# A change to a kernel

A Trainium2 kernel in raw Bass. Each change is traced through the code before it is run; then its result is given, and at the end why.

## The inputs

The reference program's inputs, by name, type and shape:

~~~text
x: float32 [4, 512, 512]
itok_BxS_13_99985: int32 [4, 512]
ctx_2048: float32 [4, 512, 512]
mask_Bx1xS2_ff0: float32 [4, 1, 512]
L0_attn_Wl: float32 [512, 640]
L0_attn_bl: float32 [640]
L0_attn_Wr: float32 [512, 640]
L0_attn_br: float32 [640]
L0_attn_conv_w: float32 [4, 1, 640]
L0_attn_conv_b: float32 [640]
L0_attn_Wa: float32 [640, 640]
L0_attn_ba: float32 [640]
L0_attn_Wi: float32 [640, 640]
L0_attn_bi: float32 [640]
L0_attn_lam: float32 [640]
L0_attn_Wo: float32 [640, 512]
L0_attn_bo: float32 [512]
L0_ffn_router_w: float32 [64, 512]
L0_ffn_router_bias: float32 [64]
L0_ffn_gate_w: float32 [64, 128, 512]
L0_ffn_up_w: float32 [64, 128, 512]
L0_ffn_down_w: float32 [64, 512, 128]
L0_ffn_sh_gate_w: float32 [2, 512, 512]
L0_ffn_sh_up_w: float32 [2, 512, 512]
L0_ffn_sh_down_w: float32 [2, 512, 512]
L1_attn_Wq: float32 [512, 512]
L1_attn_Wk: float32 [512, 512]
L1_attn_Wv: float32 [512, 512]
L1_attn_Wo: float32 [512, 512]
L1_ffn_ln1_w: float32 [512]
L1_ffn_ln2_w: float32 [512]
L1_ffn_kv_d_w: float32 [512, 128]
L1_ffn_q_d_w: float32 [512, 128]
L1_ffn_k_u_w: float32 [128, 256]
L1_ffn_v_u_w: float32 [128, 512]
L1_ffn_q_u_w: float32 [128, 256]
L1_ffn_rope_k_w: float32 [512, 256]
L1_ffn_rope_q_w: float32 [128, 256]
L1_ffn_o_w: float32 [512, 512]
L1_ffn_sh_gate: float32 [512, 256]
L1_ffn_sh_up: float32 [512, 256]
L1_ffn_sh_down: float32 [256, 512]
L1_ffn_r_gate: float32 [7, 512, 256]
L1_ffn_r_up: float32 [7, 512, 256]
L1_ffn_r_down: float32 [7, 256, 512]
L1_ffn_router_w: float32 [512, 7]
L1_ffn_router_b: float32 [7]
~~~

## The kernel

This version passes the check below. Parts that the changes do not touch are left out, as marked.

~~~python
from contextlib import ExitStack, contextmanager
import numpy as np
import concourse.bass as bass
from concourse import mybir
P = 128
B, S, D = 4, 512, 512
TOKENS = B * S
TILES = TOKENS // P
KD = D // P
HID = 640
KH = HID // P
EPS = 1e-5
F32 = mybir.dt.float32
BF16 = mybir.dt.bfloat16
I32 = mybir.dt.int32
U32 = mybir.dt.uint32
ALU = mybir.AluOpType
ACT = mybir.ActivationFunctionType
AX_X = mybir.AxisListType.X
VECTORS = ["bl", "br", "conv_b", "ba", "bi", "lam", "w0", "w1", "w2", "w3"]
class Steps:
    def __init__(self, engine, semaphore):
        self.engine, self.semaphore, self.n = engine, semaphore, 0
    def after(self, instruction):
        self.n += 1
        instruction.then_inc(self.semaphore, 1)
        self.engine.wait_ge(self.semaphore, self.n)
    def restart(self):
# ... lines 29 to 39 stand in the diff
    with ExitStack() as stage:
        yield stage
    nc.all_engine_barrier()
def col(v, name, m):
    i = VECTORS.index(name) * KH + m
    return v[:, i:i + 1]
def rglru_layer(nc, d, x1, c_scale, c_quant, route):
    with stage_of(nc) as ctx:
        def sb(name, shape, dt=F32):
            return ctx.enter_context(nc.sbuf_tensor("A_" + name, shape, dt))
        def sem(name):
            return stage_semaphore(nc, ctx, "A_" + name)
        wl, wr = sb("wl", [P, KD, HID]), sb("wr", [P, KD, HID])
        wa, wi = sb("wa", [P, KH, HID]), sb("wi", [P, KH, HID])
        wo = sb("wo", [P, KH, D])
        vec = sb("vec", [P, len(VECTORS) * KH])
        half_b = sb("half_b", [P, KH])
        z, s, s2, p, rate = (sb(n, [P, KH]) for n in ("z", "s", "s2", "p", "rate"))
# ... lines 58 to 69 left out
        ps = ctx.enter_context(nc.psum_tensor("A_ps", [P, 8, 512], F32))
        E, T = EXPERTS_B, TILES
        tok, tokf, myself = sb("tok", [P, T], I32), sb("tokf", [P, T]), sb("myself", [P, T], I32)
        before, ones, count_up = sb("before", [P, P]), sb("ones", [P, P]), sb("count_up", [P, TILES_B + 1])
# ... lines 74 to 98 left out
        def _(sp):
# ... lines 100 to 123 left out
            for b in range(B - 1):
# ... lines 125 to 131 left out
                sp.dma_start(x1[bass.ds(b * S, S), :].rearrange("(t p) n -> p t n", p=P), y[:]).then_inc(out_done, 16)
                sp.dma_start(xrow[:], d["x"][bass.ds(b * S + S, S), :].rearrange("(t p) n -> p t n", p=P)).then_inc(xr_in, 16)
# ... lines 134 to 148 left out
        def _(pool):
# ... lines 150 to 156 left out
            for b in range(B):
# ... lines 158 to 161 left out
                if b == 0:
                    pool.wait_ge(c_amax_ready, 1)
                    nc.gpsimd.partition_all_reduce(c_amax_all[:], c_amax[:, B:B + 1], P, bass.bass_isa.ReduceOp.max).then_inc(c_all_ready, 1)
                    pool.wait_ge(filled, 16)
                    pool.wait_ge(slot_ready, 1)
                    for c in range(T):
                        pool.indirect_dma_start(table, bass.IndirectOffsetOnAxis(ap=slot[:, c:c + 1], axis=0),
# ... lines 169 to 268 left out
        def _(dve):
# ... lines 270 to 310 left out
            def see_c():
                for n in range(B):
                    dve.wait_ge(c_in[n % 2], 16 * (n // 2 + 1))
                    last = nc.vector.tensor_reduce(c_amax[:, n:n + 1], c[n % 2], AX_X, ALU.max, apply_absolute_value=True)
                    last.then_inc(c_seen, 1)
                dve.wait_ge(c_seen, B)
                nc.vector.tensor_reduce(c_amax[:, B:B + 1], c_amax[:, 0:B], AX_X, ALU.max).then_inc(c_amax_ready, 1)
# ... lines 318 to 322 left out
            def quantise_c(b):
                now = c[b % 2]
                dve.wait_ge(c_in[b % 2], 16 * ((B + b) // 2 + 1))
                steps.after(nc.vector.tensor_scalar(now, now, c_scale[:], FP8_MAX, ALU.mult, ALU.min))
                steps.after(nc.vector.tensor_scalar(now, now, -FP8_MAX, None, ALU.max))
                steps.after(nc.vector.tensor_scalar(big.bitcast(I32), now.bitcast(I32), 0x7F800000, None, ALU.bitwise_and))
                steps.after(nc.vector.tensor_scalar(big, big, 2.0 ** -6, ROUND, ALU.max, ALU.mult))
                nc.vector.tensor_tensor(now, now, big, ALU.add).then_inc(c_seen, 1)
# ... lines 331 to 333 left out
                nc.vector.tensor_tensor(cq[:], now, big, ALU.subtract).then_inc(c_ready, 1)
# ... lines 335 to 339 left out
            def slots_of_tokens():
# ... lines 341 to 357 left out
                steps.after(nc.vector.tensor_reduce(slotf[:], slots4[:].rearrange("p e t -> p t e"), AX_X, ALU.add))
# ... lines 359 to 430 left out
def tokenid_expert_layer(nc, d, x1, x2, route):
    with stage_of(nc) as ctx:
        def sb(name, shape, dt=F32):
            return ctx.enter_context(nc.sbuf_tensor("B_" + name, shape, dt))
# ... lines 435 to 440 left out
        ident, power = sb("ident", [P, P]), sb("power", [P, 1])
# ... lines 442 to 446 left out
        ps = ctx.enter_context(nc.psum_tensor("B_ps", [P, 8, 512], F32))
        ident_in, gathered, stored = sem("ident_in"), sems("gathered"), sems("stored")
# ... lines 449 to 455 left out
        def _(sp):
            sp.dma_start(ident[:], d["ident"]).then_inc(ident_in, 16)
        @block.gpsimd
        def _(pool):
            last_token = pool.to_reg(TOKENS - 1)
            def gather(n):
# ... lines 462 to 464 left out
                pool.indirect_dma_start(xg[n % AHEAD][:], None, x1,
                                        bass.IndirectOffsetOnAxis(ap=row[:, n:n + 1], axis=0)).then_inc(gathered[n % AHEAD], 16)
            def scatter(n):
                pool.wait_ge(y_ready, n + 1)
                pool.indirect_dma_start(x2, bass.IndirectOffsetOnAxis(ap=who[:, n:n + 1], axis=0), y[n % AHEAD][:], None,
# ... lines 470 to 506 left out
        def _(pe):
            def turn_x(n):
# ... lines 509 to 511 left out
                for k in range(KD):
                    last = nc.tensor.transpose(ps[:, n % 2, k * P:(k + 1) * P], xg[n % AHEAD][:, k * P:(k + 1) * P], ident[:])
                last.then_inc(x_turned, 1)
            def turn_h(n):
# ... lines 516 to 518 left out
                for k in range(KD):
                    last = nc.tensor.transpose(ps[:, 4 + n % 2, k * P:(k + 1) * P], sq[n % 2][:, k * P:(k + 1) * P], ident[:])
# ... lines 521 to 523 left out
            def first_product(n, e):
# ... lines 525 to 527 left out
                for k in range(KD):
                    last = nc.tensor.matmul(ps[:, 2 + n % 2, :], xgT[n % 2][:, k, :], w[:, bass.ds(e, 1), k, :],
                                            start=(k == 0), stop=(k == KD - 1))
                last.then_inc(product1, 1)
            def second_product(n, e):
# ... lines 533 to 535 left out
                for k in range(KD):
                    last = nc.tensor.matmul(ps[:, 6 + n % 2, :], hT[n % 2][:, k, :], w[:, bass.ds(e, 1), k, :],
                                            start=(k == 0), stop=(k == KD - 1))
                last.then_inc(product2, 1)
            pe.wait_ge(ident_in, 16)
# ... lines 541 to 591 left out
def collect(nc, name, slots, shares, choices, acc, slot_rows, out_rows):
    with ExitStack() as ctx:
        def sb(n, shape, dt=F32):
            return ctx.enter_context(nc.sbuf_tensor(name + n, shape, dt))
# ... lines 596 to 613 left out
        def _(pool):
# ... lines 615 to 618 left out
            for t in range(TILES):
                for k in range(choices):
                    pool.indirect_dma_start(rows[t][k][:], None, slot_rows,
                                            bass.IndirectOffsetOnAxis(ap=slots[:, t, k:k + 1], axis=0)).then_inc(gathered[t], 16)
# ... lines 623 to 666 left out
def moe_layer(nc, d, x2, acc):
# ... lines 668 to 678 left out
    for n in range(EARLY_STEPS, LATE):
        middle.setdefault((n - EARLY_STEPS) * PAIRS // (LATE - EARLY_STEPS), []).append(n)
    with stage_of(nc) as ctx:
        def sb(name, shape, dt=F32):
            return ctx.enter_context(nc.sbuf_tensor("C_" + name, shape, dt))
# ... lines 684 to 689 left out
        ps = ctx.enter_context(nc.psum_tensor("C_ps", [P, 8, 512], F32))
# ... lines 691 to 697 left out
        ident, before, ones = sb("ident", [P, P]), sb("before", [P, P], BF16), sb("ones", [P, P], BF16)
# ... lines 699 to 732 left out
        def _(sp):
            sp.dma_start(acc[:, 0:4, :], x2[0:S, :].rearrange("(t p) n -> p t n", p=P)).then_inc(x_in[0], 16)
            for n, t in (("ident", ident), ("moe_router", router), ("moe_bias", bias), ("myself", myself)):
# ... lines 736 to 744 left out
            for w, n in zip(w_shared, ("gate", "up")):
# ... lines 746 to 755 left out
        def _(pool):
# ... lines 757 to 762 left out
            for b in range(B):
                pool.wait_ge(address_ready, b + 1)
                for t in range(GROUP):
                    for k in range(K_C):
                        pool.indirect_dma_start(slot_tokens, bass.IndirectOffsetOnAxis(ap=address[:, b, k, t:t + 1], axis=0),
# ... lines 768 to 770 left out
            for q in range(PAIRS):
                if q >= 2:
                    pool.wait_ge(xg_turned, q - 1)
                pool.indirect_dma_start(xg[q % 2][:], None, x2, bass.IndirectOffsetOnAxis(ap=token_of[:, q:q + 1], axis=0)
                                        ).then_inc(gathered[q % 2], 16)
            def collect_rows(t):
                if t >= AHEAD:
                    pool.wait_ge(summed, t - AHEAD + 1)
                for k in range(K_C):
                    pool.indirect_dma_start(row_of(t, k), None, slot_rows,
                                            bass.IndirectOffsetOnAxis(ap=slot_all[:, t, k:k + 1], axis=0)
# ... lines 782 to 785 left out
            def inverse_deviations(first, n):
                pool.wait_ge(var_ready, first + n)
                nc.gpsimd.tensor_tensor(rstd[:, first:first + n], mv[:, first:first + n, 1], power[:, 0:n], ALU.pow
# ... lines 789 to 866 left out
        def _(pe):
            def turn_batch(b):
                pe.wait_ge(x_in[b], 16)
                for k in range(KD):
                    if b * KD + k >= 2:
                        pe.wait_ge(xT_ready, b * KD + k - 1)
                    for t in range(GROUP):
                        last = nc.tensor.transpose(ps[:, 4 + k % 2, t * P:(t + 1) * P],
                                                   acc[:, b * GROUP + t, k * P:(k + 1) * P], ident[:])
# ... lines 876 to 921 left out
            def turn(q):
# ... lines 923 to 927 left out
                for k in range(KD):
                    last = nc.tensor.transpose(ps[:, 4, k * P:(k + 1) * P], xg[q % 2][:, k * P:(k + 1) * P], ident[:])
                last.then_inc(xg_turned, 1)
            def gates(q):
                pe.wait_ge(xgT_ready, q + 1)
                pe.wait_ge(ring_in[q % RING], 16 * (q // RING + 1))
                if q >= 1:
                    pe.wait_ge(hid_ready, q)
                for k in range(KD):
                    for e in (0, 1):
                        last = nc.tensor.matmul(ps[e * CAP:(e + 1) * CAP, 5, 0:2 * F_C], xgT[q % 2][:, k, e * CAP:(e + 1) * CAP],
                                                ring[q % RING][:, e, k * 2 * F_C:(k + 1) * 2 * F_C],
                                                start=(k == 0), stop=(k == KD - 1))
                last.then_inc(gated, 1)
            def turn_hidden(q):
# ... lines 943 to 947 left out
                nc.tensor.transpose(ps[:, 6, 0:P], hid[q % 2][:], ident[:]).then_inc(hid_turned, 1)
# ... lines 949 to 977 left out
            for q in range(-2, PAIRS + 1):
# ... lines 979 to 982 left out
                if 0 <= q + 1 < PAIRS:
                    gates(q + 1)
# ... lines 985 to 993 left out
        def _(dve):
            steps = Steps(dve, dve_step)
            per_choice = [P, K_C, GROUP, E_C]
            def pick(b):
                scores = ps[:, 6 + b % 2, 0:W].rearrange("p (t e) -> p t e", t=GROUP)
                dve.wait_ge(logits_ready, b + 1)
                steps.after(nc.vector.tensor_tensor(biased[:], scores, bias[:].unsqueeze(1).to_broadcast([P, GROUP, E_C]), ALU.add))
                if b >= 1:
                    dve.wait_ge(exp_ready, b)
                nc.vector.tensor_reduce(neg_max[:], scores, AX_X, ALU.max, negate=True).then_inc(max_ready, 1)
# ... lines 1004 to 1009 left out
            def choose(b):
                steps.after(nc.vector.tensor_copy(at[:], best_at[:, :, 0:K_C].rearrange("p t k -> p k t")))
                steps.after(nc.vector.tensor_tensor(chosen[:], count_up[:].unsqueeze(1).unsqueeze(1).to_broadcast(per_choice),
                                                    at[:].unsqueeze(3).to_broadcast(per_choice), ALU.is_equal))
# ... lines 1014 to 1025 left out
            def share_out(b):
                tiles = slice(b * GROUP, (b + 1) * GROUP)
                dve.wait_ge(exp_ready, b + 1)
                steps.after(nc.vector.tensor_tensor(picked[:], chosen[:], expd[b % 2][:].unsqueeze(1).to_broadcast(per_choice), ALU.mult))
                steps.after(nc.vector.tensor_reduce(share[:], picked[:], AX_X, ALU.add))
                steps.after(nc.vector.tensor_reduce(total[:], share[:].rearrange("p k t -> p t k"), AX_X, ALU.add))
                steps.after(nc.vector.reciprocal(total[:], total[:]))
                dve.wait_ge(place_ready, b + 1)
                nc.vector.tensor_tensor(
                    picked[:], chosen[:],
                    ps[:, 6 + b % 2, 0:W].rearrange("p (t e) -> p t e", t=GROUP).unsqueeze(1).to_broadcast(per_choice),
                    ALU.mult).then_inc(placed, 1)
                dve.wait_ge(placed, b + 1)
                steps.after(nc.vector.tensor_reduce(place[:], picked[:], AX_X, ALU.add))
# ... lines 1040 to 1052 left out
                steps.after(nc.vector.tensor_tensor(weight_all[:, tiles, :].rearrange("p t k -> p k t"),
                                                    share[:], total[:].unsqueeze(1).to_broadcast([P, K_C, GROUP]), ALU.mult))
# ... lines 1055 to 1100 left out
            def shifts(part, first, n):
                dve.wait_ge(rstd_ready, part + 1)
                nc.vector.scalar_tensor_tensor(out=shift[:, first:first + n], in0=mv[:, first:first + n, 0], scalar=-1.0,
                                               in1=rstd[:, first:first + n], op0=ALU.mult, op1=ALU.mult).then_inc(shift_ready, n)
# ... lines 1105 to 1185 left out
def window_attention_layer(nc, d, rows, amax_row):
    FIRST, LAST, SLOTS = -3, CHUNKS + 1, 8
    MAXIMA = (3, 3, 3, 3, 2, 2, 0, 0)
    def jobs_of(i):
# ... lines 1190 to 1193 left out
        if n < CHUNKS:
            jobs.append(("project", 2 * n))
        if i % 4 == 0 and i >= 4:
            jobs += [("turn_o", i - 4 + t) for t in range(4)]
        if n < CHUNKS:
            jobs.append(("project", 2 * n + 1))
        if i % 4 >= 2 and (i + 2) // 4 < B:
            jobs += [("values", (i + 2) // 4 * 4 + i % 4 * 2 - 4 + t) for t in (0, 1)]
# ... lines 1202 to 1207 left out
    for i in range(FIRST, LAST + 1):
# ... lines 1209 to 1211 left out
        for at in range(2 * SLOTS):
            many = max(len(pieces), 2 * SLOTS)
            now = [piece for piece in pieces[at * many // (2 * SLOTS):(at + 1) * many // (2 * SLOTS)] if piece]
            pieces_at[i, at] = now
            done_at[(i - FIRST) * 2 * SLOTS + at] = [(kind, n) for kind, n, k in now if kind.startswith("turn") or k == KD - 1]
    def done(i, at, late, *kinds):
        return [(kind, n) for kind, n in done_at.get((i - FIRST) * 2 * SLOTS + at - late, []) if kind in kinds]
    with stage_of(nc) as ctx:
        def sb(name, shape, dt=F32):
            return ctx.enter_context(nc.sbuf_tensor("D_" + name, shape, dt))
        def sem(name):
            return stage_semaphore(nc, ctx, "D_" + name)
        ident, mask = sb("ident", [P, P]), sb("mask", [P, 256])
# ... lines 1225 to 1239 left out
        ps = ctx.enter_context(nc.psum_tensor("D_ps", [P, 8, 512], F32))
        parts_dram = nc.dram_tensor("qk_parts", (8, 3, P, S), BF16).ap()
        ident_in, mask_in, wq_in, wk_in, wv_in, wo_in = (sem(n) for n in ("ident_in", "mask_in", "wq_in", "wk_in", "wv_in", "wo_in"))
# ... lines 1243 to 1254 left out
        evicted = {"turn_x": xT_ready, "project": rest_ready, "values": v_ready, "turn_o": oT_ready, "out": summed}
        block = ctx.enter_context(nc.Block())
        @block.sync
        def _(sp):
# ... lines 1259 to 1264 left out
            def restack(m):
# ... lines 1266 to 1268 left out
                for r, part, count in runs:
                    sp.dma_start(stack[r * DK:(r + count) * DK, c * HC:(c + 1) * HC, :],
                                 parts_dram[m % 8, part:part + count].rearrange("r (e h) t -> (r e) h t", e=DK)
# ... lines 1272 to 1278 left out
            sp.dma_start(ident[:], d["ident"]).then_inc(ident_in, 16)
# ... lines 1280 to 1295 left out
        def _(pool):
# ... lines 1297 to 1306 left out
            def cut(n, s):
                kb, at = s % 4, n * SLOTS + s
                for pair in (0, 1):
                    now = probs[at % 2][:, 2 * pair:2 * pair + 2, :]
                    pool.wait_ge(exp_ready, 2 * at + pair + 1)
                    last = nc.gpsimd.affine_select(now[:, :, 0:P], now[:, :, 0:P], [[0, 2], [1, P]], ALU.is_ge, 0.0, base=0, channel_multiplier=-1)
                    if kb < 3:
                        last = nc.gpsimd.affine_select(now[:, :, P:2 * P], now[:, :, P:2 * P], [[0, 2], [-1, P]], ALU.is_ge, 0.0, base=0,
# ... lines 1315 to 1326 left out
        def _(act):
# ... lines 1328 to 1340 left out
            def keep_v(n):
# ... lines 1342 to 1346 left out
                nc.scalar.copy(v[b % 2][:, t, :, 0:DK],
                               ps[:, number["values", n] % 2, :].rearrange("p (h e) -> p h e", h=HEADS)).then_inc(v_ready, 1)
# ... lines 1349 to 1370 left out
            for i in range(FIRST, LAST + 1):
                for s in range(SLOTS):
                    if 0 <= i < CHUNKS:
                        exponentials(i, s)
                    for at in (2 * s, 2 * s + 1):
                        for kind, n in done(i, at, 2, "project"):
                            middle(n)
                        for kind, n in done(i, at, 0, "turn_x", "project", "values", "turn_o"):
# ... lines 1379 to 1382 left out
                            elif kind == "values":
# ... lines 1384 to 1391 left out
        def _(pe):
            def fill(kind, n, k):
# ... lines 1394 to 1399 left out
                if kind == "turn_x":
                    for c in range(KD):
                        last = nc.tensor.transpose(ps[:, bank, c * P:(c + 1) * P], x[b][:, t, c * P:(c + 1) * P], ident[:])
                    last.then_inc(x_turned, 1)
                elif kind == "turn_o":
                    pe.wait_ge(o_ready, 8 * (b + 1))
                    for c in range(KD):
                        last = nc.tensor.transpose(ps[:, bank, c * P:(c + 1) * P], o[:, t, c * P:(c + 1) * P], ident[:])
# ... lines 1408 to 1416 left out
                elif kind == "values":
# ... lines 1418 to 1429 left out
            def scores_for_max(n, u):
# ... lines 1431 to 1437 left out
                first = 0 if t else 128
                for h in (0, 1):
                    head = c * HC + u % 4 * 2 + h
                    last = nc.tensor.matmul(ps[:, 2 + u % 2, h * 256 + first:(h + 1) * 256], q_stack[0:STACK, head, t * P:(t + 1) * P],
                                            k_stack[0:STACK, head, (t - 1) * P + first:(t + 1) * P],
                                            start=True, stop=True, skip_group_check=True)
                last.then_inc(scores_ready, 1)
            def turn_maxima(n):
                pe.wait_ge(max_ready, 16 * (n + 1))
                nc.tensor.transpose(ps[0:HC * 4, 2, 0:P], maxima[n % 2][:].rearrange("p h t -> p (h t)"), ident[:]).then_inc(max_turned, 1)
# ... lines 1448 to 1477 left out
            def turn_pv(group):
                pe.wait_ge(pv_ready, group + 1)
                for t in range(4):
                    last = nc.tensor.transpose(ps[:, 7, t * P:(t + 1) * P], pv[:, t * P:(t + 1) * P], ident[:])
                last.then_inc(pv_turned, 1)
            pe.wait_ge(ident_in, 16)
# ... lines 1484 to 1509 left out
        def _(dve):
# ... lines 1511 to 1519 left out
            def maximum(n, u):
                t = u // 4
                first = 0 if t else 128
# ... lines 1523 to 1528 left out
                for h in (0, 1):
                    head = u % 4 * 2 + h
                    now = ps[:, 2 + u % 2, h * 256 + first:(h + 1) * 256]
                    last = nc.vector.tensor_tensor_reduce(
                        now, now, mask[:, first:256],
# ... lines 1534 to 1545 left out
            def keep_o(group):
# ... lines 1547 to 1553 left out
                nc.vector.tensor_tensor(o[:, :, at:at + 4 * DK].rearrange("p t (h e) -> p t h e", h=4),
                                        turned[:, :, :, 0:DK], rden[:].unsqueeze(3).to_broadcast([P, 4, 4, DK]), ALU.mult
# ... lines 1556 to 1565 left out
            def normalise(n):
# ... lines 1567 to 1571 left out
                nc.vector.tensor_reduce(amax_row[:, n:n + 1], row, AX_X, ALU.max, apply_absolute_value=True)
# ... lines 1573 to 1595 left out
                                    rest_of_maxima(i + 1)
                                if s == 7:
                                    low_maxima(i + 1)
                            if s % 4 == 0 and 4 <= slot <= CHUNKS * SLOTS:
                                keep_pv(slot // 4 - 1)
            for kind, n in done(LAST + 1, 0, 2, "out") + done(LAST + 1, 0, 1, "out"):
                normalise(n)
FP8_MAX = 448.0
ROUND = 1.5 * 2.0 ** 20
def fp8_layer(nc, d, x, amax_row, c_scale, c_quant, load_constants):
    with stage_of(nc) as ctx:
        def sb(name, shape, dt=F32):
            return ctx.enter_context(nc.sbuf_tensor("E_" + name, shape, dt))
        def sem(name):
            return stage_semaphore(nc, ctx, "E_" + name)
        ident, ident16 = sb("ident", [P, P]), sb("ident16", [P, P], BF16)
        mask = sb("mask", [P, B, D])
# ... lines 1613 to 1619 stand in the diff
        ps = ctx.enter_context(nc.psum_tensor("E_ps", [P, 4, 512], F32))
        ident_in, mask_in, w_in = (sem(n) for n in ("ident_in", "mask_in", "w_in"))
        amax_ready, all_ready, scale_ready, inverse_ready, ident_ready = (
            sem(n) for n in ("amax_ready", "all_ready", "scale_ready", "inverse_ready", "ident_ready"))
        scaled, raised, xq_ready, turned_ready, xqT_ready, out_ready, masked, summed, var_ready, rstd_ready, shift_ready, y_ready = (
            sem(n) for n in ("scaled", "raised", "xq_ready", "turned_ready", "xqT_ready", "out_ready", "masked", "summed",
                             "var_ready", "rstd_ready", "shift_ready", "y_ready"))
        dve_step, pool_step = sem("dve_step"), sem("pool_step")
        def rows(b):
            return x[:, b * 4:b * 4 + 4, :].rearrange("p t n -> p (t n)")
        block = ctx.enter_context(nc.Block())
        @block.sync
        def _(sp):
            sp.dma_start(ident[:], d["ident"]).then_inc(ident_in, 16)
            for b in range(B):
                sp.dma_start(mask[:, b, :], d["mask"][b].partition_broadcast(P)).then_inc(mask_in, 16)
            for b in range(B):
                sp.dma_start(wq[:, b].rearrange("p k n -> p (k n)"), c_quant[b]).then_inc(w_in, 16)
            load_constants(sp)
        @block.gpsimd
# ... lines 1640 to 1647 stand in the diff
                    pool.wait_ge(var_ready, t + 1)
                    nc.gpsimd.tensor_tensor(rstd[:, t:t + 1], mv[:, t, 1:2], power[:], ALU.pow).then_inc(rstd_ready, 1)
            for b in range(B):
                pool.wait_ge(raised, b + 1)
                if b >= 2:
                    pool.wait_ge(turned_ready, (b - 1) * KD)
                nc.gpsimd.tensor_tensor(xq[b % 2][:].rearrange("p t n -> p (t n)"), work[b % 2][:], big[b % 2][:],
                                        ALU.subtract).then_inc(xq_ready, 1)
                pool.wait_ge(scaled, b + 1)
                for t in range(4):
                    last = nc.gpsimd.tensor_tensor(x[:, b * 4 + t, :], x[:, b * 4 + t, :], mask[:, b, :], ALU.add)
                last.then_inc(masked, 1)
                if b:
                    inverse_deviations(b - 1)
            inverse_deviations(B - 1)
        @block.scalar
        def _(act):
# ... lines 1665 to 1673 left out
                    nc.scalar.copy(xqT[b % 2][:, k, :], turned[:, k, 0:S]).then_inc(xqT_ready, 1)
            def normalise(b):
                for t in range(b * 4, b * 4 + 4):
                    act.wait_ge(shift_ready, t + 1)
                    nc.scalar.activation(x[:, t, :], x[:, t, :], ACT.Identity, bias=shift[:, t:t + 1],
                                         scale=rstd[:, t:t + 1]).then_inc(y_ready, 1)
            act.wait_ge(scale_ready, 1)
            scale_rows(0)
            scale_rows(1)
            keep_turned(0)
            scale_rows(2)
            keep_turned(1)
            scale_rows(3)
            normalise(0)
            keep_turned(2)
            normalise(1)
            keep_turned(3)
            normalise(2)
# ... lines 1692 to 1697 stand in the diff
                for k in range(KD):
                    if b:
                        pe.wait_ge(xqT_ready, (b - 1) * KD + k + 1)
                    for t in range(4):
                        last = nc.tensor.transpose(turned[:, k, t * P:(t + 1) * P], xq[b % 2][:, t, k * P:(k + 1) * P], ident16[:])
                    last.then_inc(turned_ready, 1)
                pe.wait_ge(xqT_ready, (b + 1) * KD)
                pe.wait_ge(w_in, 16 * B)
                for t in range(4):
                    if b:
                        pe.wait_ge(summed, (b - 1) * 4 + t + 1)
                    for k in range(KD):
                        last = nc.tensor.matmul(ps[:, t, :], xqT[b % 2][:, k, t * P:(t + 1) * P], wq[:, b, k, :],
                                                start=(k == 0), stop=(k == KD - 1))
                    last.then_inc(out_ready, 1)
# ... lines 1713 to 1728 stand in the diff
                steps.after(nc.vector.tensor_scalar(w[:], w[:], FP8_MAX, -FP8_MAX, ALU.min, ALU.max))
                if b >= 2:
                    dve.wait_ge(xq_ready, b - 1)
                steps.after(nc.vector.tensor_scalar(g[:].bitcast(I32), w[:].bitcast(I32), 0x7F800000, None, ALU.bitwise_and))
                steps.after(nc.vector.tensor_scalar(g[:], g[:], 2.0 ** -6, ROUND, ALU.max, ALU.mult))
                nc.vector.tensor_tensor(w[:], w[:], g[:], ALU.add).then_inc(raised, 1)
            def sums(b):
                dve.wait_ge(masked, b + 1)
                for i in range(4):
                    t = b * 4 + i
                    dve.wait_ge(out_ready, t + 1)
                    nc.vector.scalar_tensor_tensor(out=x[:, t, :], in0=ps[:, i, :], scalar=inverse[:], in1=x[:, t, :],
                                                   op0=ALU.mult, op1=ALU.add).then_inc(summed, 1)
                    dve.wait_ge(summed, t + 1)
                    steps.after(nc.vector.bn_stats(stats[:], x[:, t, :]))
                    steps.after(nc.vector.bn_aggr(mv[:, t, :], stats[:]))
                    nc.vector.tensor_scalar(mv[:, t, 1:2], mv[:, t, 1:2], EPS, None, ALU.add).then_inc(var_ready, 1)
            def shifts(b):
# ... lines 1747 to 1769 left out
def latent_layer(nc, d, acc, amax_row, c_scale, c_quant, out):
    with stage_of(nc) as ctx:
        def sb(name, shape, dt=F32):
            return ctx.enter_context(nc.sbuf_tensor("G_" + name, shape, dt))
        hT = sb("hT", [P, KD, TOKENS])
        at_all, share_all = sb("at_all", [P, TILES, TOP_K]), sb("share_all", [P, TILES, TOP_K])
        ident, ln2, spare = sb("ident", [P, P]), sb("ln2", [P, KD]), sb("spare", [P, 2 * KD * S])
# ... lines 1777 to 1786 left out
        with ExitStack() as constants:
# ... lines 1788 to 1797 left out
            ident_in, ln1_in, low_in, rope_in, features_in, v_in, mask_in, wo_in, choice_in, places_in = (sem(n) for n in (
                "ident_in", "ln1_in", "low_in", "rope_in", "features_in", "v_in", "mask_in", "wo_in", "choice_in", "places_in"))
            def load_constants(sp):
                sp.dma_start(ident[:], d["ident"]).then_inc(ident_in, 16)
# ... lines 1802 to 1814 left out
                for t, n in zip(places, ("before_less", "ones", "myself", "count_up")):
                    sp.dma_start(t[:], d[n][:, 0:TILES_G] if n == "count_up" else d[n]).then_inc(places_in, 16)
            fp8_layer(nc, d, acc, amax_row, c_scale, c_quant, load_constants)
            inner = constants
            weights = turn, mask32, rope, half_rows, ln1, w_kvd, w_qd, w_qn, w_qr, w_kn, w_kr, w_vu, wo, router, bias
            arrivals = ident_in, ln1_in, low_in, rope_in, features_in, v_in, mask_in, wo_in, choice_in, places_in
            latent_attention(nc, d, weights, arrivals, inner, acc, hT, at_all, share_all, ident, ln2, spare, shared, places, choices, table, normed)
        nc.all_engine_barrier()
        latent_experts(nc, d, ctx, acc, hT, at_all, share_all, ident, ln2, shared, places, choices, table, normed, out)
def latent_attention(nc, d, weights, arrivals, ctx, acc, hT, at_all, share_all, ident, ln2, spare, shared, places, choices, table, normed):
    CHUNKS = B * GROUP
    FIRST, LAST, SLOTS = -3, CHUNKS, 6
# ... lines 1827 to 1831 left out
    def jobs_of(i):
        def front(b):
            return [("turn_x", 4 * b + k) for k in range(KD)] + [("low", 2 * b), ("low", 2 * b + 1)]
        def features(b, half):
            n = 4 * b + 2 * half
            return [("rope", n), ("rope", n + 1), ("turn", n), ("nope", n), ("turn", n + 1), ("nope", n + 1)]
        def values(b):
            return [("values", 4 * b + t) for t in range(4)]
        def outs(b):
            return [("out", 4 * b + t) for t in range(4)]
        def choice(b):
            return [("turn_h", 4 * b + t) for t in range(4)] + [("logits", b), ("turn_z", b)]
        def gates(u, m):
            return [("gate", MF * u + m), ("up", MF * u + m)]
        def downs(u):
            return [("down", 4 * u + t) for t in range(4)]
        if i < 0:
            return (front(0), features(0, 0), values(0))[i - FIRST]
        b, k = divmod(i, GROUP)
        ahead = b + 1 < B
        if b == B:
            h = choice(b - 1)
            return outs(b - 1) + gates(1, 0) + h[:4] + gates(1, 1) + h[4:] + downs(1) + [("count", b - 1)]
        if k == 0:
            return outs(b - 1) if b else features(0, 1)
# ... lines 1857 to 1864 stand in the diff
        return KD if kind in ("low", "out", "logits", "gate", "up") or (kind == "rope" and n % 2) else 1
    COST = {"turn_x": 0.44, "turn_h": 0.44, "turn_z": 0.3, "count": 0.4}
    LAST_AT = {"out": 0, "gate": 4, "up": 4, "turn_h": 5, "logits": 7, "turn_z": 8, "down": 8, "count": 11}
    pieces_at, done_at, order = {}, {}, []
    for i in range(FIRST, LAST + 1):
        pieces = [(kind, n, k) for kind, n in jobs_of(i) for k in range(pieces_of(kind, n))]
        total = sum(COST.get(p[0], 0.86) for p in pieces)
        spent, room = 0.0, 0.0
        for at in range(2 * SLOTS):
            room += ROOM[at % 4] / (sum(ROOM) * SLOTS / 2)
            now = []
            if i == LAST:
                room = 0.0
                while pieces and at >= LAST_AT[pieces[0][0]] + (pieces[0][1] % 4 if pieces[0][0] == "out" else pieces[0][1] % 2 * 2 if pieces[0][0] in ("gate", "up") else 0):
                    now.append(pieces.pop(0))
            if i == -2 and at == 9 or at == 8 and (i == 0 or i > 0 and i % GROUP > 1):
                room = 1.0
            while pieces and (room >= 1.0 or at == 2 * SLOTS - 1 or spent + COST.get(pieces[0][0], 0.86) / 2 <= room * total):
                spent += COST.get(pieces[0][0], 0.86)
                now.append(pieces.pop(0))
            if at == TURN_M and 0 <= i + 1 < CHUNKS:
                now.append(("turn_m", i + 1, 0))
            pieces_at[i, at] = now
            order += [(kind, n) for kind, n, k in now if k == 0]
            done_at[(i - FIRST) * 2 * SLOTS + at] = [(kind, n) for kind, n, k in now if k == pieces_of(kind, n) - 1]
# ... lines 1890 to 1899 left out
    unit_before = dict(zip(units[1:], units[:-1]))
    def sb(name, shape, dt=F32):
        return ctx.enter_context(nc.sbuf_tensor("F_" + name, shape, dt))
# ... lines 1903 to 1905 left out
    ident_in, ln1_in, low_in, rope_in, features_in, v_in, mask_in, wo_in, choice_in, places_in = arrivals
    ident16 = sb("ident16", [P, P], BF16)
# ... lines 1908 to 1938 left out
    ps = ctx.enter_context(nc.psum_tensor("F_ps", [P, 8, 512], F32))
# ... lines 1940 to 1957 left out
    evicted = {"turn_x": xT_ready, "low": low_ready, "rope": raw_ready, "turn": turned_taken, "nope": nope_ready,
               "values": v_ready, "out": summed, "turn_m": m_rest_ready, "turn_h": h_kept, "logits": zT_ready, "turn_z": e_ready,
               "count": count_kept, "gate": gu_ready, "up": hid_ready, "down": shared_added}
# ... lines 1961 to 1966 left out
    def _(sp):
# ... lines 1968 to 1978 left out
        for i in range(FIRST, LAST + 1):
            if i == CHUNKS - GROUP:
                sp.wait_ge(x_turned, 4 * B)
                sp.wait_ge(raw_in_psum, 4 * B)
                for t, n in zip(shared, ("gate", "up", "down")):
# ... lines 1984 to 1993 left out
    def _(pool):
# ... lines 1995 to 2021 left out
        def scatter_choice(c):
            if c == 0:
                pool.wait_ge(filled, 16)
                pool.wait_ge(places_in, 16 * 4)
            if c % 8 == 0:
                pool.wait_ge(address_ready, c // 8 + 1)
            pool.indirect_dma_start(table, bass.IndirectOffsetOnAxis(ap=address_all[:, c:c + 1], axis=0),
                                    myself[:, c // TOP_K:c // TOP_K + 1], None).then_inc(scattered, 16)
        waiting = []
        inverse_root(0)
        for i in range(FIRST, LAST + 1):
            for s in range(SLOTS):
                for at in (2 * s, 2 * s + 1):
                    for kind, n in done(i, at, 0, "rope", "out"):
                        if kind == "rope":
                            times_cosine(n)
                        else:
                            inverse_root_of_h(n)
                    if at == 2 * s and s % 2 == 0 and 0 <= i < CHUNKS:
                        cut(i, s // 2)
                        for c in waiting[:2]:
                            scatter_choice(c)
                        waiting = waiting[2:]
                    for kind, b in done(i, at, 3, "count"):
                        if b < B - 1:
                            waiting += range(8 * b, 8 * b + 8)
                    if at == 3 and i >= 0 and i % GROUP == 0 and i // GROUP + 1 < B:
                        inverse_root(i // GROUP + 1)
        pool.wait_ge(scattered, 16 * 8 * (B - 1))
    @block.scalar
    def _(act):
        def bank_of(kind, n):
            return ps[:, 6 + number[kind, n] % 2, :]
        def keep_xT(n):
            act.wait_ge(x_turned, n + 1)
            k = n % 4
            nc.scalar.activation(xT[:, k, :], bank_of("turn_x", n), ACT.Copy, scale=ln1[:, k:k + 1]).then_inc(xT_ready, 1)
        def keep_low(n):
            act.wait_ge(low_in_psum, n + 1)
            nc.scalar.copy((kvT if n % 2 else qdT)[:], bank_of("low", n)).then_inc(low_ready, 1)
        def keep_raw(n):
            act.wait_ge(raw_in_psum, n + 1)
            if n >= 2:
                act.wait_ge(turned_in_psum, n - 1)
                act.wait_ge(plain_ready, n - 1)
            nc.scalar.copy(raw[n % 2][:], bank_of("rope", n)).then_inc(raw_ready, 1)
        def keep_nope(n):
            b, half = n // 4, n // 2 % 2
            act.wait_ge(nope_in_psum, n + 1)
# ... lines 2071 to 2076 left out
        def keep_v(n):
# ... lines 2078 to 2081 left out
            nc.scalar.copy(v[b % 2][:, t, :], bank_of("values", n)).then_inc(v_ready, 1)
# ... lines 2083 to 2116 left out
        for i in range(FIRST, LAST + 1):
            for s in range(SLOTS):
                if s % 2 == 0 and 0 <= i < CHUNKS:
                    exponentials(i, s // 2)
                for at in (2 * s, 2 * s + 1):
                    for kind, n in done(i, at, 0, "turn_x", "low", "rope", "nope", "values", "turn_m", "logits", "turn_z", "gate"):
# ... lines 2123 to 2130 left out
                        elif kind == "values":
# ... lines 2132 to 2141 left out
    def _(pe):
        def fill(kind, n, k):
# ... lines 2144 to 2150 left out
            if kind == "turn_x":
                pe.wait_ge(xn_ready, 4 * (b + 1))
                for c in range(4):
                    last = nc.tensor.transpose(bank[:, c * P:(c + 1) * P], xn[:, c, t * P:(t + 1) * P], ident[:])
# ... lines 2155 to 2180 left out
            elif kind == "values":
# ... lines 2182 to 2191 left out
            elif kind == "turn_h":
                pe.wait_ge(hn_ready, n + 1)
                for c in range(KD):
                    last = nc.tensor.transpose(bank[:, c * P:(c + 1) * P], h[:, t, c * P:(c + 1) * P], ident[:])
# ... lines 2196 to 2203 left out
            elif kind == "turn_z":
                pe.wait_ge(zT_ready, n + 1)
                for c in range(4):
                    last = nc.tensor.transpose(bank[:, c * R:(c + 1) * R], plain[0][0:R, c * P:(c + 1) * P], ident[0:R, 0:R])
                last.then_inc(z_turned, 1)
            elif kind == "count":
# ... lines 2210 to 2232 left out
            else:
                pe.wait_ge(max_ready, 3 * n + 3)
                nc.tensor.transpose(bank[0:4 * GROUP, 0:P], neg_max[n % 2][:].rearrange("p r t -> p (r t)"), ident[:]
# ... lines 2236 to 2240 left out
        def scores_for_max(n, u):
# ... lines 2242 to 2248 left out
            for t, at, w in SEEN[u]:
# ... lines 2250 to 2253 left out
                for r in range(GROUP):
                    last = nc.tensor.matmul(ps[:, r, at + t * P:at + w], ident16[:], mask[:], start=False, stop=True,
# ... lines 2256 to 2288 left out
        pe.wait_ge(ident_in, 16)
# ... lines 2290 to 2305 left out
    def _(dve):
        steps = Steps(dve, dve_step)
# ... lines 2308 to 2338 left out
        def maximum(n, u):
# ... lines 2340 to 2342 left out
            for t, at, w in SEEN[u]:
                last = nc.vector.tensor_reduce(neg_max[n % 2][:, :, t], ps[:, 0:GROUP, at:at + w], AX_X, ALU.max, negate=True)
# ... lines 2345 to 2372 left out
        def keep_h(n):
            dve.wait_ge(h_turned, n + 1)
            dve.wait_ge(choice_in, 16 * 3)
            nc.vector.tensor_tensor(hT[:, :, n * P:(n + 1) * P], bank_of("turn_h", n).rearrange("p (k m) -> p k m", k=KD),
                                    ln2[:].unsqueeze(2).to_broadcast([P, KD, P]), ALU.mult).then_inc(h_kept, 1)
# ... lines 2378 to 2392 left out
        def choose(b):
# ... lines 2394 to 2401 left out
            steps.after(nc.vector.tensor_reduce(total[:], best[:, :, 0:TOP_K], AX_X, ALU.add))
            steps.after(nc.vector.reciprocal(total[:], total[:]))
            steps.after(nc.vector.tensor_scalar(total[:], total[:], 1.0 / 16, None, ALU.mult))
            steps.after(nc.vector.tensor_tensor(share_all[:, 4 * b:4 * b + 4, :], best[:, :, 0:TOP_K],
                                                total[:].to_broadcast([P, 4, TOP_K]), ALU.mult))
        def mark(b):
# ... lines 2408 to 2412 left out
            steps.after(nc.vector.tensor_tensor(
                onehot[:], count_up[:, 0:R].unsqueeze(2).to_broadcast([P, R, 8]),
                at_all[:, 4 * b:4 * b + 4, :].rearrange("p t k -> p (t k)").unsqueeze(1).to_broadcast([P, R, 8]), ALU.is_equal))
# ... lines 2416 to 2421 left out
        def place(b):
            dve.wait_ge(counted, b + 1)
            now = slice(8 * b, 8 * b + 8)
            if b == B - 1:
                nc.vector.tensor_copy(totals[:], bank_of("count", b)[:, 8 * R:9 * R])
            nc.vector.tensor_tensor(chosen.rearrange("p e j -> p (e j)"), onehot[:].rearrange("p e j -> p (e j)"),
                                    bank_of("count", b)[:, 0:8 * R], ALU.mult).then_inc(count_kept, 1)
            dve.wait_ge(count_kept, b + 1)
            steps.after(nc.vector.tensor_reduce(place_all[:, now], chosen.rearrange("p e j -> p j e"), AX_X, ALU.add))
            steps.after(nc.vector.scalar_tensor_tensor(out=chosen[:, 0, :], in0=at_all[:, 4 * b:4 * b + 4, :].rearrange("p t k -> p (t k)"),
                                                       scalar=float(TOKENS), in1=place_all[:, now], op0=ALU.mult, op1=ALU.add))
            nc.vector.tensor_copy(address_all[:, now], chosen[:, 0, :]).then_inc(address_ready, 1)
            dve.wait_ge(address_ready, b + 1)
        mean_squares(0)
        dve.wait_ge(ident_in, 16)
        nc.vector.tensor_copy(ident16[:], ident[:]).then_inc(presets, 1)
        normalise(0)
        for i in range(FIRST, LAST + 1):
            for s in range(SLOTS):
# ... lines 2441 to 2443 left out
                for at in (2 * s, 2 * s + 1):
# ... lines 2445 to 2462 left out
                    for kind, n in done(i, at, 1, "count"):
# ... lines 2464 to 2481 left out
def latent_experts(nc, d, ctx, acc, hT, at_all, share_all, ident, ln2, shared, places, choices, table, normed, out):
    def sb(name, shape, dt=F32):
        return ctx.enter_context(nc.sbuf_tensor("G_" + name, shape, dt))
# ... lines 2485 to 2492 left out
    ps = ctx.enter_context(nc.psum_tensor("G_ps", [P, 8, 512], F32))
# ... lines 2494 to 2500 left out
    with ExitStack() as inner:
# ... lines 2502 to 2536 left out
        def _(sp):
# ... lines 2538 to 2544 left out
            with sp.Fori(0, PASSES) as i:
                for j in (0, 1):
                    sp.wait_ge(y_ready[j], i + 1)
                    sp.dma_start(slot_rows[bass.ds((i * 2 + j) * P, P), :], y[j][:]).then_inc(stored[j], 16)
# ... lines 2549 to 2551 left out
        def _(pool):
            for c in range(T - 2 * GROUP, T):
                pool.indirect_dma_start(table, bass.IndirectOffsetOnAxis(ap=address_all[:, c:c + 1], axis=0),
# ... lines 2555 to 2557 left out
            pool.indirect_dma_start(whoT[:], None, table.rearrange("(r p) o -> r (p o)", p=P),
                                    bass.IndirectOffsetOnAxis(ap=row_at[0:TILES_G, 0:1], axis=0)).then_inc(gathered_who, 16)
            pool.wait_ge(who_ready, 1)
            steps = Steps(pool, pool_step)
            with pool.Fori(0, PASSES) as i:
                for j in (0, 1):
                    pool.wait_ge(x_turned[j], i)
                    steps.after(nc.gpsimd.tensor_copy(row_now[j][:], who[:, bass.ds(i * 2 + j, 1)]))
                    pool.indirect_dma_start(xg[j][:], None, normed,
                                            bass.IndirectOffsetOnAxis(ap=row_now[j][:], axis=0)).then_inc(gathered[j], 16)
                steps.restart()
        @block.scalar
        def _(act):
# ... lines 2571 to 2586 left out
            def step(i, c, first, last):
                a = c % 2
                if not first:
# ... lines 2590 to 2593 left out
                if not first:
# ... lines 2595 to 2599 left out
        def _(pe):
# ... lines 2601 to 2621 left out
            nc.tensor.transpose(ps[:, 6, 0:TILES_G], whoT_f[:], ident[0:TILES_G, 0:TILES_G]).then_inc(who_turned, 1)
# ... lines 2623 to 2627 left out
            def turn_x(i, c):
# ... lines 2629 to 2631 left out
                for k in range(KD):
                    last = nc.tensor.transpose(ps[:, a, k * P:(k + 1) * P], xg[a][:, k * P:(k + 1) * P], ident[:])
                last.then_inc(x_turned[a], 1)
            def turn_hid(i, c):
# ... lines 2636 to 2638 left out
                for k in range(MF):
                    last = nc.tensor.transpose(ps[:, 4 + a, k * P:(k + 1) * P], tile_hid[a][:, k * P:(k + 1) * P], ident[:])
                last.then_inc(hid_turned[a], 1)
            def expert(i, c):
                return pe.value_load(tile_expert[0:1, bass.ds(i * 2 + c, 1)], min_val=0, max_val=R - 1)
            def gates(i, c, e):
                a = c % 2
                pe.wait_ge(xT_ready[a], done(i, c))
                pe.wait_ge(tile_hid_ready[a], done_before(i, c))
                for k in range(KD):
                    last = nc.tensor.matmul(ps[:, 2 + a, :], xgT[a][:, k, :], gate_up[:, bass.ds(e, 1), k, :],
                                            start=(k == 0), stop=(k == KD - 1))
                last.then_inc(product1[a], 1)
            def down(i, c, e):
# ... lines 2653 to 2655 left out
                for m in range(MF):
                    last = nc.tensor.matmul(ps[:, 6 + a, :], hidT[a][:, m, :], w_down[:, bass.ds(e, 1), m, :],
                                            start=(m == 0), stop=(m == MF - 1))
                last.then_inc(product2[a], 1)
            def step(i, c, first, last):
                e_now = expert(i, c)
                e_before = None if first else expert(i, c - 1)
                if not last:
                    turn_x(i, c + 1)
                if not first:
                    turn_hid(i, c - 1)
                gates(i, c, e_now)
                if not first:
# ... lines 2669 to 2674 left out
        def _(dve):
# ... lines 2676 to 2683 left out
            nc.vector.tensor_reduce(row_of[:, 0:1], reached[:, 0:R - 1], AX_X, ALU.add)
            steps.after(nc.vector.tensor_tensor(start[:, 0:R - 1], reached[:, 0:R - 1], tiles[:, 0:R - 1], ALU.mult))
            steps.after(nc.vector.tensor_reduce(row_of[:, 1:2], start[:, 0:R - 1], AX_X, ALU.add))
# ... lines 2687 to 2725 left out
            def keep_xT(i, c):
# ... lines 2727 to 2729 left out
                nc.vector.tensor_tensor(xgT[a][:], ps[:, a, :].rearrange("p (k m) -> p k m", k=KD),
                                        ln2[:].unsqueeze(2).to_broadcast([P, KD, P]), ALU.mult).then_inc(xT_ready[a], 1)
            def step(i, c, first, last):
# ... lines 2733 to 2740 left out
                if first or c == 2:
# ... lines 2742 to 2747 left out
def program(nc, d, out):
# ... lines 2749 to 2757 left out
    rows, amax_row = nc.alloc_sbuf_tensor("rows", [P, TILES, D], F32).ap(), nc.alloc_sbuf_tensor("amax_row", [P, TILES], F32).ap()
    moe_layer(nc, d, x[2], rows)
    window_attention_layer(nc, d, rows, amax_row)
    latent_layer(nc, d, rows, amax_row, c_scale, c_quant, out)
def mixed(w, size):
    return np.ascontiguousarray(w.reshape(-1, w.shape[1] // P, P // size, size).transpose(0, 1, 3, 2).reshape(w.shape))
def lay_out(inputs):
# ... lines 2765 to 2824 left out
    a["ident"] = np.eye(P, dtype=np.float32)
# ... lines 2826 to 2837 left out
~~~

## The check

Each version is built for the chip and then run in the instruction-level simulator with its race detector on. The run must end, and the outputs must be finite and agree with the reference within bounds. A version can fail by a data race, a semaphore race, a deadlock, NaN or inf, wrong values, a read of memory that it has not written, or a refusal by the build. The simulator fills memory that was never written with NaN and refuses most reads of bytes that still belong to an earlier tile. The race detector takes semaphore waits and drains, with what follows from them, as order. Queue order serves between TensorE's matmuls and transposes, except in the row-tile case below; on another engine it does not order a compute instruction's write after an earlier compute instruction's read, whatever the distance. It also counts as data races, when nothing orders them, two engines on one PSUM bank and 32-partition quadrant, reads included; two matmuls from different row tiles of one tiling mode into one bank and quadrant; and two Pool instructions in which different Q7 cores both read or both write the same 16 partitions, the cores being counted from each operand's start partition. A wait on an engine's compute instruction covers its earlier compute instructions. Most reads of SBUF or PSUM bytes last written under another tensor's name are refused, padding included.

## Change 1, to the kernel above

~~~diff
--- before.py
+++ after.py
@@ -29,11 +29,22 @@
         self.engine.sem_clear(self.semaphore)
         self.n = 0
 PREFETCH = ("D_x_in", "F_x_in")
+STAGE_NUMBERS = {}
+def clear_semaphores(nc, stage):
+    numbers = sorted(STAGE_NUMBERS.pop(id(stage)))
+    first = numbers[0]
+    for now, following in zip(numbers, numbers[1:] + [None]):
+        if following != now + 1:
+            nc.sync.sem_clear(range(first, now + 1))
+            first = following
 def stage_semaphore(nc, stage, name):
     if name.split("_", 1)[1].startswith(("scattered", "gathered", "stored")) or name in PREFETCH:
         return nc.alloc_semaphore(name)
     semaphore = stage.enter_context(nc.semaphore(name))
-    stage.callback(nc.sync.sem_clear, semaphore)
+    if id(stage) not in STAGE_NUMBERS:
+        STAGE_NUMBERS[id(stage)] = []
+        stage.callback(clear_semaphores, nc, stage)
+    STAGE_NUMBERS[id(stage)].append(semaphore.num)
     return semaphore
 @contextmanager
 def stage_of(nc):
@@ -1613,7 +1624,7 @@
         wq, xq = sb("wq", [P, B, KD, D], BF16), [sb(f"xq{j}", [P, 4, D], BF16) for j in (0, 1)]
         work, big = [sb(f"work{j}", [P, 4 * D]) for j in (0, 1)], [sb(f"big{j}", [P, 4 * D]) for j in (0, 1)]
         xqT = [sb(f"xqT{j}", [P, KD, S], BF16) for j in (0, 1)]
-        amax, amax_all = sb("amax", [P, 1]), sb("amax_all", [P, 1])
+        amax_wide, amax_all = sb("amax_wide", [P, P]), sb("amax_all", [P, 1])
         scale, inverse, power = sb("scale", [P, 1]), sb("inverse", [P, 1]), sb("power", [P, 1])
         stats, mv, rstd, shift = sb("stats", [P, 6]), sb("mv", [P, TILES, 2]), sb("rstd", [P, TILES]), sb("shift", [P, TILES])
         turned = ctx.enter_context(nc.psum_tensor("E_turned", [P, 4, 2 * 512], BF16))
@@ -1640,8 +1651,6 @@
         def _(pool):
             steps = Steps(pool, pool_step)
             steps.after(nc.gpsimd.memset(power[:], -0.5))
-            pool.wait_ge(amax_ready, 1)
-            nc.gpsimd.partition_all_reduce(amax_all[:], amax[:], P, bass.bass_isa.ReduceOp.max).then_inc(all_ready, 1)
             pool.wait_ge(mask_in, 16 * B)
             def inverse_deviations(b):
                 for t in range(b * 4, b * 4 + 4):
@@ -1692,6 +1701,9 @@
             normalise(3)
         @block.tensor
         def _(pe):
+            pe.wait_ge(ident_in, 16)
+            pe.wait_ge(amax_ready, 1)
+            nc.tensor.transpose(ps[:, 0, 0:P], amax_wide[:], ident[:]).then_inc(all_ready, 1)
             pe.wait_ge(ident_ready, 1)
             for b in range(B):
                 pe.wait_ge(xq_ready, b + 1)
@@ -1713,16 +1725,18 @@
         @block.vector
         def _(dve):
             steps = Steps(dve, dve_step)
-            nc.vector.tensor_reduce(amax[:], amax_row[:], AX_X, ALU.max).then_inc(amax_ready, 1)
-            dve.wait_ge(ident_in, 16)
-            nc.vector.tensor_copy(ident16[:], ident[:]).then_inc(ident_ready, 1)
+            steps.after(nc.vector.tensor_reduce(amax_all[:], amax_row[:], AX_X, ALU.max))
+            nc.vector.tensor_copy(amax_wide[:], amax_all[:].to_broadcast([P, P])).then_inc(amax_ready, 1)
             dve.wait_ge(all_ready, 1)
+            steps.after(nc.vector.tensor_reduce(amax_all[:], ps[:, 0, 0:P], AX_X, ALU.max))
             steps.after(nc.vector.tensor_scalar(amax_all[:], amax_all[:], 1e-12, None, ALU.max))
             steps.after(nc.vector.reciprocal(scale[:], amax_all[:]))
             nc.vector.tensor_scalar(scale[:], scale[:], FP8_MAX, None, ALU.mult).then_inc(scale_ready, 1)
             dve.wait_ge(scale_ready, 1)
             steps.after(nc.vector.tensor_tensor(inverse[:], scale[:], c_scale[:], ALU.mult))
             steps.after(nc.vector.reciprocal(inverse[:], inverse[:]))
+            dve.wait_ge(ident_in, 16)
+            nc.vector.tensor_copy(ident16[:], ident[:]).then_inc(ident_ready, 1)
             def quantise(b):
                 w, g = work[b % 2], big[b % 2]
                 dve.wait_ge(scaled, b + 1)
@@ -1857,8 +1871,8 @@
         if k == 1:
             return (front(b + 1) if ahead else gates(0, 0)) + (choice(b - 1) if b else [])
         if not ahead:
-            return [("count", b - 1)] + gates(0, 1) if k == 2 else downs(0)
-        return ([("count", b - 1)] if b else []) + features(b + 1, 0) + values(b + 1) if k == 2 else features(b + 1, 1)
+            return gates(0, 1) + [("count", b - 1)] if k == 2 else downs(0)
+        return features(b + 1, 0) + ([("count", b - 1)] if b else []) + values(b + 1) if k == 2 else features(b + 1, 1)
     def pieces_of(kind, n):
         if kind == "down":
             return MF
~~~

### Trace

1. Hunks in order.
 - Helper hunk: `STAGE_NUMBERS` and `clear_semaphores` replace one `sem_clear` per semaphore with one per contiguous number range, from a callback pushed at a stage's first semaphore.
 - Stage E buffers: `amax` [P,1] becomes `amax_wide` [P,P] F32, about 0.5 KiB more per partition.
 - Stage E Pool: the wait on `amax_ready` and `partition_all_reduce` go.
 - Stage E PE: waits on `ident_in` and `amax_ready`, then a transpose into `ps[:, 0, 0:P]`, incrementing `all_ready`.
 - Stage E DVE: reduce, broadcast copy, reduce from PSUM; the `ident16` copy moves later.
 - Stage F `jobs_of`: at k == 2, `("count", b - 1)` moves behind `features(b + 1, 0)`, or behind `gates(0, 1)` when `not ahead`.

2. Range arithmetic. For numbers [7, 8, 9, 12] the pairs are (7,8), (8,9), (9,12), (12,None). The third clears range(7,10) and sets first = 12; the fourth clears range(12,13). A lone number gives range(n, n+1). No outside number enters a range, so persistent semaphores such as `scattered`, returned before registration, stay untouched.

3. Callback timing. Could a semaphore be handed out again before its clear? The callback is pushed just after the first semaphore, so the exit releases the block and the later semaphores first, then clears, then releases the first semaphore. Only exits run between, so nothing is allocated there. The clears are still issued on `nc.sync` before `nc.all_engine_barrier()`, in `stage_of` and after the `constants` block. `id(stage)` is taken from live stacks and popped at exit. Whether `sem_clear` takes a range object is not visible in the printed code; its use looks intended, and a small doubt stays.

4. Stage E values. `tensor_reduce(amax_all, amax_row)` is followed by `steps.after`, so the broadcast copy reads settled bytes. The copy writes all of `amax_wide` [128,128], then increments `amax_ready`. PE waits for that and for `ident_in` at 16. The transpose gives out[i,j] = wide[j,i] = maximum of partition j, so each PSUM row holds all 128 maxima and its maximum is the global one. Operands are F32 in SBUF and output is F32 in PSUM, which is legal. DVE reads one PSUM input, also legal.

5. Stage E hazards. DVE rewrites `amax_all` after the copy read it. Between them stands `dve.wait_ge(all_ready, 1)`, which needs the transpose, which needed the copy's increment; that orders them. Bank 0 of `ps` is next written by PE at b = 0, t = 0. PE first waits on `ident_ready`, which DVE increments after the PSUM reduce has been waited for by `steps.after`. The Trainium skill's PSUM page asks for guarding by bank and quadrant, and this wait gives it. `turned` (4 banks) and `ps` (4 banks) are separate. The first matmul there has `start=(k == 0)`.

6. Stage E cycles. The DVE path to `amax_ready` waits only on itself; PE needs the sync DMA and DVE; DVE then needs PE. There is no cycle. Pool keeps the `power` memset and its step wait, and no other printed line needs the removed all-reduce. ACT still starts from `scale_ready`. Growth of 0.5 KiB cannot be summed, since the constants of stage G are left out.

7. Stage F, moved count: which engines follow its position? DVE calls its work at `done(i, at, 1, "count")`. Pool runs `done(i, at, 3, "count")` and, if b < 3, does `waiting += range(8 * b, 8 * b + 8)`. Draining happens only in `if at == 2 * s and s % 2 == 0 and 0 <= i < CHUNKS`, with `waiting[:2]`. With SLOTS = 6 that means at = 0, 4, 8, so three drains of two per chunk, up to i = 15. At one `at`, the drain comes before the addition.

8. First trip, count(0), b = 1, k = 2, i = 6. It is now behind `features(2, 0)`. `at == 8` with i % 4 = 2 > 1 sets room to 1.0, so everything is placed by at = 8, and Pool adds by at = 11. Four drains are needed, and i = 7 and 8 supply six. This is harmless. The middle trip, count(1) at i = 10, is drained likewise over i = 11 and 12.

9. Last trip, count(2). i = 14 gives divmod(14, 4) = (3, 2) and `ahead` false, so jobs are `gates(0, 1) + [("count", 2)]`. Gate and up have `KD` = 4 pieces each: eight at 0.86 = 6.88, plus count 0.4, total 7.28. Count is last, so it needs 6.88 + 0.2 <= room * 7.28, i.e. room >= 0.9725. The room increments repeat every four `at` and are divided by sum(ROOM) * 3, so after at = 0..7 the room is exactly 2/3 whatever the left-out ROOM values. Count therefore cannot be placed by at = 7; at = 8 sets room = 1.0 and places it. Its done entry is (14, 8).

10. Pool for that entry. Using the index form printed for the D stage's `done`, late 3 makes it appear at i = 14, at = 11. Drains at (14,0), (14,4), (14,8) are past. Those left are (15,0), (15,4), (15,8): two choices each, six in all. c = 16..21 are issued; 22 and 23 stay in `waiting`. i = 16 = CHUNKS fails `i < CHUNKS`.

11. Was the old order enough? There count was the first job at i = 14, needing only 0.2 <= room * 7.28, so room 0.0275, met in the first slots and at the latest by at = 3, where room is 1/3. Pool then added by at = 6, leaving at least (14,8) and three drains of i = 15: at least four drains, enough for eight choices. The changed order leaves only three.

12. What does the shortage do? Directly after the loop stands `pool.wait_ge(scattered, 16 * 8 * (B - 1))`, that is 384. The scatters issued number 8 + 8 + 6 = 22, giving 22 * 16 = 352. The only printed increment of this stage's `scattered` is in `scatter_choice`, and no printed line flushes `waiting`. `latent_experts` handles only c from `T - 2 * GROUP`, and only after the barrier. So Pool waits for 384 for ever, and the barrier behind it is never passed.

13. Other places. Bank numbers come from `order`, which is rebuilt with the new positions, so `number` follows. DVE's `mark` comes no later relative to the count than before. `chosen` seems to be a view of another buffer, whose owner is in left-out lines; a race there is possible but not shown.

14. Weighing. The semaphore ranges and the PE maximum hold up by `zip(...)` and `ident_ready`. The Pool shortage is fixed by the Python schedule, independent of timing: 352 against 384. The forecast is a hang at the Pool wait at the end of latent attention. A race on the moved count's buffers ranks below it as merely possible.

Verdict before the run: it deadlocks (chance of passing: 4 in 100).

### Result

The version deadlocked.

~~~text
DeadlockException: Deadlock detected!
simulate(): machine quiescent with 5 timeline(s) still parked — deadlock:
  The program has branches, so an instruction said to be still to come may never run.
  Core 0: PL is stuck at I-19171 (UnconditionalBranch, just after kernel.py:2020): F_scattered (Sem155) is 352 and must be >= 384. Everything found on this core that adds to it has run; PL I-15196 (DMACopy, kernel.py:2042) is the last in program order.
  Core 0: DVE is stuck at I-19180 (EventSemaphore, just after kernel.py:2447): barrier_Pool_Activation_PE_DVE_SP_release (Sem97) is 0 and must be >= 1. PL I-19185 (EventSemaphore) would add 4, but comes 3 instructions after I-19171, where PL is stuck; 4 more instructions would add to it.
  Core 0: PE is stuck at I-19178 (EventSemaphore, just after kernel.py:2230): barrier_Pool_Activation_PE_DVE_SP_release (Sem97) is 0 and must be >= 1. PL I-19185 (EventSemaphore) would add 4, but comes 3 instructions after I-19171, where PL is stuck; 4 more instructions would add to it.
  Core 0: ACT is stuck at I-19176 (EventSemaphore, just after kernel.py:2113): barrier_Pool_Activation_PE_DVE_SP_release (Sem97) is 0 and must be >= 1. PL I-19185 (EventSemaphore) would add 4, but comes 3 instructions after I-19171, where PL is stuck; 4 more instructions would add to it.
  Core 0: SP is stuck at I-19182 (EventSemaphore, just before kernel.py:38): barrier_Pool_Activation_PE_DVE_SP_release (Sem97) is 0 and must be >= 1. PL I-19185 (EventSemaphore) would add 4, but comes 3 instructions after I-19171, where PL is stuck; 4 more instructions would add to it.
~~~

## Trying a fix

Steps 9 to 12 found this fault: `F_scattered` (Sem155) stands at 352, Pool needs 384, and `("count", 2)` behind `gates(0, 1)` leaves c = 22 and 23 in `waiting`. A repair must issue both before the wait; a flush keeps the new order.

~~~diff
--- before.py
+++ after.py
@@ -2062,4 +2062,6 @@
                     if at == 3 and i >= 0 and i % GROUP == 0 and i // GROUP + 1 < B:
                         inverse_root(i // GROUP + 1)
+        for c in waiting:
+            scatter_choice(c)
         pool.wait_ge(scattered, 16 * 8 * (B - 1))
     @block.scalar
~~~

The flush issues the two scatters left over, so 24 * 16 = 384 is reached whatever slot the count takes. Their addresses are covered by the `address_ready` wait at c = 16, and no other engine has to move for them. The remaining risk is a fault that the hang hid: a race on `chosen` or the count's bank at its new place, or a fault in the range clears. These are possible, but no printed line shows one. Chance of passing: 84 in 100.

The patched version passed the check.

The run confirms the cause: with the two left-over scatters issued, the closing wait is met and the outputs agree (the patched version was not run on a chip). The patch cures the fault, since the missing table entries are really written, and it adds no wait. The count keeps its later place. Two scatters leave the loop's slots and run after it. No run tested the other hunks alone.

## Why change 1 failed

A wait for a fixed total needs every increment in that total to be issued. This follows from the code and was borne out by the message. Before the change, the early place of the last count protected these lines: it left at least one drain of its own chunk beside those of the last chunk. On a chip, no instruction could supply the missing increments either, so Pool would hang there too (not run).

The trace in hindsight. Steps 9 and 10 decided it, with the count's placement at at = 8 and the drains left after it; both hold.

Step 10 took the late form of `done` from the D stage, because the F stage's own is left out; the result supports it. Step 3's doubt whether `sem_clear` takes a range is settled for the build, which accepted it. Step 13's possible race on `chosen` rested on left-out lines. The patched version keeps the moved count and passed, so the detector reported no race there.

To carry over. When a job moves later in a build-time schedule whose follow-up work is drained a fixed amount per slot, count the drains left after its last occurrence. Compare the instructions issued with the constant in the closing wait.
